# A change to a kernel

A Trainium2 kernel in raw Bass. Each change is traced through the code before it is run; then its result is given, and at the end why.

## The inputs

From the reference program:

~~~python
kernel_name = 'mk_decoder_preln_d1_seqx_r4_1216a4'
~~~

The reference program's inputs, by name, type and shape:

~~~text
x: float32 [4, 1024, 256]
ctx_1024: float32 [4, 77, 256]
L0_attn_Wq: float32 [256, 256]
L0_attn_bq: float32 [256]
L0_attn_Wk: float32 [256, 256]
L0_attn_bk: float32 [256]
L0_attn_Wv: float32 [256, 256]
L0_attn_bv: float32 [256]
L0_attn_Wo: float32 [256, 256]
L0_attn_bo: float32 [256]
L0_attn_orf: float32 [64, 16]
L0_xattn_Wq: float32 [256, 256]
L0_xattn_bq: float32 [256]
L0_xattn_Wk: float32 [256, 256]
L0_xattn_bk: float32 [256]
L0_xattn_Wv: float32 [256, 256]
L0_xattn_bv: float32 [256]
L0_xattn_Wo: float32 [256, 256]
L0_xattn_bo: float32 [256]
L0_ffn_gate_w: float32 [16, 256]
L0_ffn_w_gate_up: float32 [16, 256, 256]
L0_ffn_w_down: float32 [16, 128, 256]
L0_ffn_shared_w_gate: float32 [704, 256]
L0_ffn_shared_w_up: float32 [704, 256]
L0_ffn_shared_w_down: float32 [256, 704]
L0_ffn_shared_gate_w: float32 [1, 256]
~~~

## The kernel

This version passes the check below. Parts that the changes do not touch are left out, as marked.

~~~python
from contextlib import ExitStack
import concourse.bass as bass
from concourse import mybir
F32 = mybir.dt.float32
I32 = mybir.dt.int32
ALU = mybir.AluOpType
ACT = mybir.ActivationFunctionType
AX_X = mybir.AxisListType.X
P = 128
B, L, D = 4, 1024, 256
H, DK, M = 16, 16, 64
SKV = 77
E, FF, SFF = 16, 128, 704
T = B * L // P
TPC = 4
CH = T // TPC
CT = TPC * P
KD = D // P
HV = H * (DK + 1)
HV2 = 2 * (DK + 1)
PAIRS = H // 2
SF = [P] * (SFF // P) + ([SFF % P] if SFF % P else [])
NF = len(SF)
SW = (NF - 1) * P
assert 2 * SF[-1] == P
CB = 5
ST = (2 * T * P + E * (P - 1)) // P
ST = -(-ST // 8) * 8
EW = KD * 2 * FF + D
KEPS = 1e-6
LN_EPS = 1e-5
NCONST = 9
NLATE = 4
def wait(eng, sem, value):
    if not (isinstance(value, int) and value <= 0):
        eng.wait_ge(sem, value)
def decoder_layer(nc, x, ctxT, wqT, bq, wkT, bk, wvT, bv, woT, bo, orfT,
                  xwq, xbq, xwkT, xbk, xwvT, xbv, xwoT, xbo,
                  gwT, wgu, wdn, sgT, suT, sdT, ident_d, tri_d, normblk_d, desc16_d, iota_d, out):
    slots_x = nc.dram_tensor("slots_x", (ST * P, D), F32, kind="Internal").ap()
    slots_y = nc.dram_tensor("slots_y", (ST * P, D), F32, kind="Internal").ap()
    with ExitStack() as ctx:
        def sb(name, shape, dt=F32):
            return ctx.enter_context(nc.sbuf_tensor(name, shape, dt))[tuple(slice(None) for _ in shape)]
        def sem(name):
            return ctx.enter_context(nc.semaphore(name))
        def bank(name):
            return ctx.enter_context(nc.psum_tensor(name, [P, 512], F32))
        X = sb("X", [P, T, D])
        XT = sb("XT", [P, KD, T * P])
        XN3 = sb("XN3", [P, T * D])
        ARENA = sb("ARENA", [P, 12288])
        WA = sb("WA", [P, 4, KD, D])
        XWO = sb("XWO", [P, KD, D])
        VP = sb("VP", [P, B, D])
        GK = sb("GK", [P, KD, B * SKV])
        GQ = sb("GQ", [P, B * SKV])
        KVN = sb("KVN", [P, 2, B * HV])
        SG = sb("SG", [P, KD, SW])
        SU = sb("SU", [P, KD, SW])
        SGU = sb("SGU", [P, KD, P])
        SD = sb("SD", [P, NF, D])
        GW = sb("GW", [P, KD, E + 1])
        R = sb("R", [P, 4 * M])
        IDENT = sb("IDENT", [P, P])
        TRI = sb("TRI", [P, P])
        ONES = sb("ONES", [P, P])
        EPS = sb("EPS", [P, P])
        BQK = sb("BQK", [P, 2, KD])
        XB = sb("XB", [P, 3, KD])
        BVR = sb("BVR", [P, D])
        BOR = sb("BOR", [P, D])
        XBOR = sb("XBOR", [P, D])
        HALF = sb("HALF", [P, 4])
        DEN = sb("DEN", [P, TPC, H])
        REC = sb("REC", [P, TPC, H])
        SMX = sb("SMX", [P, 3, TPC])
        SOFT = sb("SOFT", [P, 3, TPC * SKV])
        PROBT = sb("PROBT", [P, CT])
        LOG = sb("LOG", [P, T, E + 1])
        RW = sb("RW", [P, 2, T])
        SIG = sb("SIG", [P, T])
        SLOT = sb("SLOT", [P, 2, T], I32)
        EID = sb("EID", [P, ST], I32)
        SMALL = sb("SMALL", [P, 12, T])
        DESC = sb("DESC", [P, E])
        IOTA = sb("IOTA", [P, ST])
        lnbuf = [[sb(f"ln{n}_{w}", [P, TPC] + s) for w, s in (("st", [6]), ("mv", [2]), ("ve", []), ("rstd", []))]
                 for n in range(3)]
        KDT = ARENA[:, 0:4096].rearrange("p (b q n) -> p b q n", b=2, q=4)
        QPHI = ARENA[:, 4096:8192].rearrange("p (i n) -> p i n", i=8)
        XBQ = ARENA[:, 11264:11264 + KD * P].rearrange("p (k n) -> p k n", k=KD)
# ... lines 93 to 95 left out
        XN = ARENA[:, 8192:9216].rearrange("p (j d) -> p j d", j=TPC)
        X2T = ARENA[:, 9216:10240].rearrange("p (h n) -> p h n", h=KD)
        AT = ARENA[:, 10240:11264].rearrange("p (h n) -> p h n", h=KD)
        ATT = ARENA[:, 11264:12288].rearrange("p (j d) -> p j d", j=TPC)
        WEXP = ARENA.rearrange("p (e n) -> p e n", e=E)
        VEXT = XN3[:, 0:8 * HV].rearrange("p (b j n) -> p b j n", b=2, j=TPC)
        KPHI = XN3[:, 2176:4224].rearrange("p (b n) -> p b n", b=2)
        n0 = 4224
        CTXT = XN3[:, n0:n0 + 616].rearrange("p (h n) -> p h n", h=KD)
        KT = XN3[:, n0 + 616:n0 + 1232].rearrange("p (h n) -> p h n", h=KD)
        VT = XN3[:, n0 + 1232:n0 + 1848].rearrange("p (h n) -> p h n", h=KD)
        XWQ, XWK, XWV = (XN3[:, n0 + 1848 + 512 * i:n0 + 2360 + 512 * i].rearrange("p (h n) -> p h n", h=KD)
                         for i in range(3))
        VSUM = XN3[:, 7608:7608 + HV]
        XN3T = XN3[:, :].rearrange("p (t d) -> p t d", t=T)
        ZERO = ARENA[:, 4096:6144]
        KVX = KVN[:, 0, :].rearrange("p (b n) -> p b n", b=B)
        NB = KVN[:, 1, :].rearrange("p (b n) -> p b n", b=B)
        HT = [KVN[:, i // 2, 512 * (i % 2):512 * (i % 2) + 512] for i in range(3)]
        SDIF, PEXP, PROB = (SOFT[:, i, :].rearrange("p (j n) -> p j n", j=TPC) for i in range(3))
        WQ, WK, WV, WO = (WA[:, i] for i in range(4))
        spare = WA[:, 1:3].rearrange("p w k n -> p (w k n)")
        KVXB = spare[:, 0:HV]
        GKB = spare[:, 272:272 + KD * 80].rearrange("p (k n) -> p k n", k=KD)
        GQB = spare[:, 432:432 + SKV]
        VPB = spare[:, 512:512 + D]
        SIL = [WA[:, i].rearrange("p k n -> p (k n)") for i in (0, 3)]
        TMP = [ARENA[:, 4096 + 512 * i:4608 + 512 * i] for i in range(5)]
        CUM = [ARENA[:, 6656 + 768 * i:7424 + 768 * i].rearrange("p (t e) -> p t e", e=E) for i in range(2)]
        GE = ARENA[:, 0:ST * E].rearrange("p (s e) -> p s e", e=E)
        XE = XN3[:, 0:1024].rearrange("p (b d) -> p b d", b=4)
        XET = XN3[:, 1024:1536].rearrange("p (b d) -> p b d", b=2)
        ESIL = XN3[:, 1536:1792].rearrange("p (b d) -> p b d", b=2)
        HE = XN3[:, 1792:2048].rearrange("p (b d) -> p b d", b=2)
        HET = XN3[:, 2048:2304].rearrange("p (b d) -> p b d", b=2)
        YE = XN3[:, 2304:3328].rearrange("p (b d) -> p b d", b=4)
        YG = XN3[:, 4096:8192].rearrange("p (b d) -> p b d", b=16)
        pT = [bank("pT0"), bank("pT1")]
        pK = [bank("pK0"), bank("pK1")]
        pF = [bank("pF0"), bank("pF1")]
        pO = [bank("pO0"), bank("pO1")]
        pN = [pK[0], pK[1], pO[0], pO[1]]
        pS = pT[1][:, 0:TPC * 80].rearrange("p (j n) -> p j n", j=TPC)
        pR = pT[0][:, 0:TPC * 32].rearrange("p (j n) -> p j n", j=TPC)
# ... lines 140 to 153 left out
        xbq_rdy = sem("xbq_rdy")
        ln = [[sem(f"ln{n}_{w}") for w in ("st", "mv", "ve", "rstd", "xn")] for n in range(3)]
        xt_save = [sem(f"xt_save{i}") for i in range(2)]
        t1_ps, t1_a, t1_d = sem("t1_ps"), sem("t1_a"), sem("t1_d")
# ... lines 158 to 166 left out
        qf_ps, q_exp = sem("qf_ps"), sem("q_exp")
        kvx_in, xat_in = sem("kvx_in"), sem("xat_in")
        n_ps, n_add, n_rec, att_rdy = sem("n_ps"), sem("n_add"), sem("n_rec"), sem("att_rdy")
        at_ps, at_a, at_d = sem("at_ps"), sem("at_a"), sem("at_d")
        wo_ps, x1 = sem("wo_ps"), sem("x1")
        t2_ps, t2_a, t2_d = sem("t2_ps"), sem("t2_a"), sem("t2_d")
        s_ps, s_add, s_max, s_dif, s_exp, s_step, prob = (sem(n) for n in ("s_ps", "s_add", "s_max", "s_dif", "s_exp", "s_step", "prob"))
        pt_ps, pt_ev = sem("pt_ps"), sem("pt_ev")
        o_ps, x2 = sem("o_ps"), sem("x2")
        t3_ps, t3_a, t3_d = sem("t3_ps"), sem("t3_a"), sem("t3_d")
# ... lines 177 to 191 left out
        def apart(eng):
            eng.sem_inc(passed, 1)
        def tok(a, c):
            return a[bass.ds(c * CT, CT), :].rearrange("(p j) d -> p j d", j=TPC)
        def feat(a):
            return a.rearrange("(k p) n -> p k n", p=P)
        block = ctx.enter_context(nc.Block())
        @block.sync
        def _(sp):
            n = [0] * 4
            for c, s in ((0, ld_x[0]), (1, ld_x[1])):
                sp.dma_start(X[:, TPC * c:TPC * c + TPC, :], tok(x, c)).then_inc(s, 16)
                for dst, src in (((WK, wkT), (WV, wvT)) if c == 0 else ()):
                    sp.dma_start(dst, feat(src)).then_inc(ld_kv, 16)
            for dst, src in ((CTXT, feat(ctxT)), (XWK, feat(xwkT)), (XWV, feat(xwvT)), (XWQ, feat(xwq)), (XWO, feat(xwoT))):
                sp.dma_start(dst, src).then_inc(ld_ctx, 16)
            for c in range(2, CH):
                sp.dma_start(X[:, TPC * c:TPC * c + TPC, :], tok(x, c)).then_inc(ld_x[2], 16)
            for dst, src in ((WQ, wqT), (WO, woT)):
                sp.dma_start(dst, feat(src)).then_inc(ld_attn, 16)
            for dst, src in ((SG, feat(sgT)[:, :, 0:SW]), (SU, feat(suT)[:, :, 0:SW]), (GW, feat(gwT)),
                             (SGU[:, :, 0:SF[-1]], feat(sgT)[:, :, SW:SFF]), (SGU[:, :, SF[-1]:P], feat(suT)[:, :, SW:SFF]),
                             (SD[:, 0:NF - 1, :], feat(sdT[0:(NF - 1) * P, :])), (SD[0:SF[-1], NF - 1, :], sdT[(NF - 1) * P:SFF, :])):
                sp.dma_start(dst, src).then_inc(ld_ffn, 16)
            sp.wait_ge(cleared, 7)
            flat = slots_x.rearrange("(p r) d -> p (r d)", p=P)
            per = ST * D // 10
            def zero(i):
                sp.dma_start(flat[:, bass.ds(i * per, per)], ZERO[:, 0:per]).then_inc(zeroed, 16)
            def save(c, src, rdy_a, rdy_d, n, s):
                sp.wait_ge(rdy_a, n)
                sp.wait_ge(rdy_d, n)
                sp.dma_start(XT[:, :, bass.ds(c * CT, CT)], src).then_inc(s, 16)
            zero(0)
            zero(1)
            with sp.Fori(0, B) as b:
                for i in range(2):
                    save(2 * b + i, X1T[:, i], t1_a, t1_d, 2 * b + i + 1, xt_save[i])
                    zero(2 * b + i + 2)
            with sp.Fori(0, CH) as d:
                sp.wait_ge(ln[2][4], TPC * (d + 1))
                sp.dma_start(XN3T[:, bass.ds(TPC * d, TPC), :], XN3C).then_inc(xt_save[1], 16)
# ... lines 234 to 242 left out
            def load(s, k):
                wait(sp, e_t, s - 3)
                sp.dma_start(XE[:, k % 4, :], slots_x[bass.ds(s * P, P), :]).then_inc(xe_in[k % 4], 16)
            def store(s, k):
                sp.wait_ge(e_yev, s + 1)
                sp.dma_start(slots_y[bass.ds(s * P, P), :], YE[:, k % 4, :]).then_inc(ye_out[k % 4], 16)
            for s in range(8):
                load(s, s)
            with sp.Fori(1, ST // 8) as g:
                for k in range(8):
                    load(8 * g + k, k)
# ... lines 254 to 262 left out
        def _(pool):
# ... lines 264 to 268 left out
            pool.memset(KVN[:, 0, :], 0.0).then_inc(cleared, 1)
            pool.memset(ZERO, 0.0).then_inc(cleared, 1)
            def rstd(c, n):
                _, mv, ve, rs = lnbuf[n]
                _, s_mv, s_ve, s_rstd, _ = ln[n]
                pool.wait_ge(s_mv, TPC * (c + 1))
                apart(pool)
                pool.tensor_scalar(ve[:, :], mv[:, :, 1], LN_EPS, None, ALU.add).then_inc(s_ve, 1)
                pool.wait_ge(s_ve, c + 1)
                pool.tensor_tensor(rs[:, :], ve[:, :], HALF[:, :], ALU.pow).then_inc(s_rstd, 1)
            pool.wait_ge(cleared, 2)
            def values_sum(c, par):
                pool.wait_ge(v_ev, 2 * c + 2)
                wait(pool, eps_ps, c)
                apart(pool)
                pool.tensor_tensor(VSUM, VEXT[:, par, 0, :], VEXT[:, par, 1, :], ALU.add).then_inc(v_sum, 1)
                for j in range(2, TPC):
                    pool.wait_ge(v_sum, 3 * c + j - 1)
                    pool.tensor_tensor(VSUM, VSUM, VEXT[:, par, j, :], ALU.add).then_inc(v_sum, 1)
            rstd(0, 0)
            pool.wait_ge(cleared, 7)
            with pool.Fori(0, B - 1) as b:
                for i in range(2):
                    rstd(2 * b + i + 1, 0)
                    values_sum(2 * b + i, i)
            rstd(CH - 1, 0)
            values_sum(CH - 2, 0)
            values_sum(CH - 1, 1)
            pool.wait_ge(ln[0][4], TPC * CH)
            pool.wait_ge(ld_late, 16 * NLATE)
            with pool.Fori(0, CH) as c:
                xc = X[:, bass.ds(TPC * c, TPC), :]
                pool.tensor_tensor(xc, xc, BOR[:, None, :].to_broadcast((P, TPC, D)), ALU.add).then_inc(bo_in, 1)
            def attn_state(c):
                wait(pool, n_ps, TPC * c)
                apart(pool)
                pool.tensor_copy(KVXB, KVX[:, c // 2, :]).then_inc(kvx_in, 1)
            def ctx_products(d):
                wait(pool, o_ps, 2 * d)
                apart(pool)
                pool.tensor_copy(GKB[:, :, 0:SKV], GK[:, :, bass.ds((d // 2) * SKV, SKV)]).then_inc(xat_in, 1)
                pool.tensor_copy(GQB, GQ[:, bass.ds((d // 2) * SKV, SKV)]).then_inc(xat_in, 1)
                pool.tensor_copy(VPB[0:SKV, :], VP[0:SKV, d // 2, :]).then_inc(xat_in, 1)
            pool.wait_ge(nb_ev, B)
            attn_state(0)
            rstd(0, 1)
            with pool.Fori(1, CH) as c:
                attn_state(c)
                ctx_products(c - 1)
                rstd(c - 1, 2)
                rstd(c, 1)
            ctx_products(CH - 1)
            rstd(CH - 1, 2)
            pool.wait_ge(slots_rdy, 1)
            pool.wait_ge(zeroed, 160)
            pool.wait_ge(xt_save[1], 16 * (B + CH))
            for t in range(T):
                for j in range(2):
                    pool.indirect_dma_start(slots_x, bass.IndirectOffsetOnAxis(ap=SLOT[:, j, t:t + 1], axis=0),
                                            XN3T[:, t, :], None).then_inc(sc, 16)
            for k in range(4):
                pool.wait_ge(ye_out[k], 16 * (ST // 4))
            for t in range(T):
                if t >= 8:
                    pool.wait_ge(comb, t - 7)
                for j in range(2):
                    k = 2 * (t % 8) + j
                    pool.indirect_dma_start(YG[:, k, :], None, slots_y,
                                            bass.IndirectOffsetOnAxis(ap=SLOT[:, j, t:t + 1], axis=0)).then_inc(yg_in[k], 16)
        @block.scalar
        def _(act):
            with nc.allow_non_contiguous_dma(reason="a few hundred bias values"):
                for dst, src in ((IDENT[:, :], ident_d),
                                 (BQK[:, 0, :], bq.rearrange("(k p) -> p k", p=P)), (BQK[:, 1, :], bk.rearrange("(k p) -> p k", p=P)),
                                 (BVR[:, :], bv[None, :].to_broadcast((P, D))),
                                 (XB[:, 0, :], xbq.rearrange("(k p) -> p k", p=P)), (XB[:, 1, :], xbk.rearrange("(k p) -> p k", p=P)),
                                 (XB[:, 2, :], xbv.rearrange("(k p) -> p k", p=P)),
                                 (XBOR[:, :], xbo[None, :].to_broadcast((P, D)))):
                    act.dma_start(dst, src).then_inc(ld_const, 16)
                act.wait_ge(cleared, 1)
                act.dma_start(R[64:128, :], normblk_d).then_inc(ld_const, 16)
                for h in range(4):
                    act.dma_start(R[DK * h:DK * h + DK, M * h:M * h + M], orfT).then_inc(orf_in, 16)
                for dst, src in ((BOR[:, :], bo[None, :].to_broadcast((P, D))), (TRI[:, :], tri_d),
                                 (DESC[:, :], desc16_d.to_broadcast((P, E))), (IOTA[:, :], iota_d.to_broadcast((P, ST)))):
                    act.dma_start(dst, src).then_inc(ld_late, 16)
            def exp_k(c, j, par):
                for half in range(2):
                    n = TPC * c + j
                    act.wait_ge(kf_ps, 2 * n + half + 1)
                    if half == 0:
                        wait(act, kv_ps, n - 1)
                    act.activation(KPHI[:, j % 2, 512 * half:512 * half + 512], pF[half][:, :], ACT.Exp).then_inc(k_exp, 1)
            def square(c, dst, bias, ps, lin, sq, qs=range(4)):
                for q in qs:
                    if q < 2:
                        act.wait_ge(lin, 2 * c + q + 1)
                        act.activation(dst[64:128, q, :], dst[0:64, q, :], ACT.Square).then_inc(sq, 1)
                    else:
                        r = 64 * (q % 2)
                        act.wait_ge(ps, 2 * c + 2)
                        act.activation(dst[0:64, q, :], pK[1][r:r + 64, :], ACT.Identity, bias=bias[r:r + 64, 1:2])
                        act.activation(dst[64:128, q, :], pK[1][r:r + 64, :], ACT.Square, bias=bias[r:r + 64, 1:2]).then_inc(sq, 1)
            def front(c, par):
                act.wait_ge(t1_ps, 2 * c + 1)
                wait(act, xt_save[par], 16 * ((c - par) // 2))
                act.copy(X1T[:, par, 0, :], pT[0][:, :]).then_inc(t1_a, 1)
            def body1(c, d, par):
                if d is not None:
                    exp_k(d, 0, 1 - par)
                if c is not None:
                    front(c, par)
                if d is not None:
                    exp_k(d, 1, 1 - par)
                if c is not None:
                    square(c, KDT[:, par], BQK[:, 1], k_ps, k_lin, k_sq)
                if d is not None:
                    exp_k(d, 2, 1 - par)
                    exp_k(d, 3, 1 - par)
            act.wait_ge(ld_const, 16 * NCONST)
            body1(0, None, 0)
            body1(1, 0, 1)
            with act.Fori(1, B) as b:
                body1(2 * b, 2 * b - 1, 0)
                body1(2 * b + 1, 2 * b, 1)
            body1(None, CH - 1, 0)
            def exp_q(c, lo, hi):
                for i in range(lo, hi):
                    act.wait_ge(qf_ps, 8 * c + i + 1)
                    act.activation(QPHI[:, i, :], pF[i % 2][:, :], ACT.Exp).then_inc(q_exp, 1)
            def body2(c, d, e):
# ... lines 400 to 403 left out
                if d is not None:
                    act.wait_ge(t2_ps, 2 * d + 1)
                    act.copy(X2T[:, 0, :], pT[0][:, :]).then_inc(t2_a, 1)
                if c is not None:
                    exp_q(c, 5, 8)
# ... lines 409 to 415 left out
                if d is not None:
                    act.wait_ge(pt_ps, d + 1)
                    act.copy(PROBT[0:SKV, :], pT[0][0:SKV, :]).then_inc(pt_ev, 1)
                if c is not None:
                    act.wait_ge(at_ps, 2 * c + 1)
# ... lines 421 to 423 left out
            body2(1, 0, None)
            with act.Fori(1, B) as b:
                body2(2 * b, 2 * b - 1, 2 * b - 2)
                body2(2 * b + 1, 2 * b, 2 * b - 1)
            def silu(u, f):
                i = NF * u + f
                act.wait_ge(g_ps, i + 1)
                wait(act, h_rdy, i - 1)
                act.activation(SIL[f % 2][P - SF[f]:P, :], pK[f % 2][0:SF[f], :], ACT.Silu).then_inc(silu_rdy, 1)
            def shared(u):
                for f in range(NF):
                    silu(u, f)
            def copy_x3(e, bank):
                act.wait_ge(t3_ps, 2 * e + 1)
                act.wait_ge(xt_save[0], 16 * (B + e))
                act.copy(X3T[:, 0, :], bank[:, :]).then_inc(t3_a, 1)
# ... lines 440 to 442 left out
            act.wait_ge(t2_ps, 2 * d + 1)
            act.copy(X2T[:, 0, :], pT[0][:, :]).then_inc(t2_a, 1)
            silu(0, 1)
            act.wait_ge(s_dif, d + 1)
            act.activation(PEXP, SDIF, ACT.Exp, scale=float(D) ** -0.5).then_inc(s_exp, 1)
            silu(0, 2)
            act.wait_ge(pt_ps, d + 1)
            act.copy(PROBT[0:SKV, :], pT[0][0:SKV, :]).then_inc(pt_ev, 1)
            silu(0, 3)
            copy_x3(d, pT[0])
# ... lines 453 to 456 left out
            silu(0, 5)
            with act.Fori(1, CB) as u:
                shared(u)
            def copy_xt(s, k):
                act.wait_ge(e_t, s + 1)
                wait(act, e_gu, s - 1)
                act.copy(XET[:, k % 2, :], pT[k % 2][:, 0:D]).then_inc(e_tev, 1)
            def silu_e(s, k):
                act.wait_ge(e_gu, s + 1)
                wait(act, e_h, s - 1)
                act.activation(ESIL[:, k % 2, :], pK[k % 2][:, 0:FF], ACT.Silu).then_inc(e_silu, 1)
            def copy_y(s, k, n):
                act.wait_ge(e_dn, s + 1)
                wait(act, ye_out[k % 4], 16 * n)
                act.copy(YE[:, k % 4, :], pO[k % 2][:, 0:D]).then_inc(e_yev, 1)
            for s in range(8):
                copy_xt(s, s)
                if s >= 1:
                    silu_e(s - 1, s - 1)
                if s >= 3:
                    copy_y(s - 3, s - 3, (s - 3) // 4)
            with act.Fori(1, ST // 8) as g:
                for k in range(8):
                    copy_xt(8 * g + k, k)
# ... lines 481 to 483 left out
            for s in range(ST - 3, ST):
                copy_y(s, s, s // 4)
            with act.Fori(CB, CH) as u:
                shared(u)
        @block.tensor
        def _(pe):
            def mm(out_, lhsT, rhs, start=True, stop=True, **kw):
                return pe.matmul(out_, lhsT, rhs, start=start, stop=stop, **kw)
            def project(dst, w, src, m):
                for k in range(KD):
                    last = mm(dst[:, 0:src[k].shape[-1]], w[:, k, m * P:m * P + P], src[k], start=(k == 0), stop=(k == KD - 1))
                return last
            def t1(c):
                pe.wait_ge(ln[0][4], TPC * (c + 1))
                wait(pe, v_ev, 2 * c)
                for h in range(KD):
                    for j in range(TPC):
                        last = pe.transpose(pT[h][:, j * P:j * P + P], XN[:, j, h * P:h * P + P], IDENT[:, :])
                    last.then_inc(t1_ps, 1)
            def k_proj(c, par):
                pe.wait_ge(t1_a, c + 1)
                pe.wait_ge(t1_d, c + 1)
                for m in range(KD):
                    project(pK[m][:, :], WK, [X1T[:, par, k, :] for k in range(KD)], m).then_inc(k_ps, 1)
            def v_proj(c, par, half):
                for j in (2 * half, 2 * half + 1):
                    for k in range(KD):
                        last = mm(pT[j // 2][:, D * (j % 2):D * (j % 2) + D], X1T[:, par, k, j * P:j * P + P], WV[:, k, :],
                                  start=(k == 0), stop=(k == KD - 1))
                    if j % 2:
                        last.then_inc(v_ps, 1)
            def k_feat(c, j, par):
                for half in range(2):
                    n = TPC * c + j
                    if j == 0:
                        pe.wait_ge(k_sq, 4 * c + 2 * half + 2)
                    wait(pe, k_exp, 2 * n - 1 + half)
                    for q in range(2):
                        last = mm(pF[half][:, 256 * q:256 * q + 256], KDT[:, par, 2 * half + q, j * P:j * P + P], R[:, :])
                    last.then_inc(kf_ps, 1)
            def kv(c, j, par):
                n = TPC * c + j
                if j == 0:
                    pe.wait_ge(v_ev, 2 * c + 2)
                first = j == 0 and par == 0
                if first:
                    wait(pe, kv_ev, c)
                pe.wait_ge(k_exp, 2 * n + 2)
                if j == 0:
                    pe.wait_ge(v_sum, 3 * c + 3)
                    mm(pO[0][:, 0:HV], EPS[:, :], VSUM, start=first, stop=False, skip_group_check=True).then_inc(eps_ps, 1)
                for p in range(PAIRS):
                    last = mm(pO[0][:, HV2 * p:HV2 * p + HV2], KPHI[:, j % 2, P * p:P * p + P],
                              VEXT[:, par, j, HV2 * p:HV2 * p + HV2], start=False, stop=(j == TPC - 1 and par == 1 and p == PAIRS - 1),
                              skip_group_check=True)
                last.then_inc(kv_ps, 1)
            def body1(c, d, par):
# ... lines 541 to 562 left out
            pe.wait_ge(ld_kv, 16 * 2)
            body1(0, None, 0)
            pe.wait_ge(ld_ctx, 16 * 5)
            pe.wait_ge(v_ev, 2)
            pe.wait_ge(k_sq, 4)
            W2 = B * SKV
            for m in range(KD):
                project(pT[m][:, 0:W2], XWK, [CTXT[:, 0, :], CTXT[:, 1, :]], m).then_inc(prep_ps, 1)
            for m in range(KD):
                project(pK[m][:, 0:W2], XWV, [CTXT[:, 0, :], CTXT[:, 1, :]], m).then_inc(prep_ps, 1)
            pe.wait_ge(prep_ev, 2)
            pe.wait_ge(xbq_rdy, 1)
            for m in range(KD):
                project(pF[m][:, 0:W2], XWQ, [KT[:, 0, :], KT[:, 1, :]], m).then_inc(prep_ps, 1)
            for k in range(KD):
                last = mm(pO[0][:, 0:W2], XBQ[:, k, :], KT[:, k, :], start=(k == 0), stop=(k == KD - 1))
            last.then_inc(prep_ps, 1)
            pe.wait_ge(prep_ev, 4)
            for b in range(B):
                dst = (pT[b // 2])[0:SKV, D * (b % 2):D * (b % 2) + D]
                for k in range(KD):
                    last = mm(dst, VT[:, k, b * SKV:b * SKV + SKV], XWO[:, k, :], start=(k == 0), stop=(k == KD - 1))
                last.then_inc(prep_ps, 1)
            pe.wait_ge(prep_ev, 11)
            pe.wait_ge(r_ready, 1)
            body1(1, 0, 1)
            with pe.Fori(1, B) as b:
                body1(2 * b, 2 * b - 1, 0)
                body1(2 * b + 1, 2 * b, 1)
            body1(None, CH - 1, 0)
            def q_proj(c):
                for m in range(KD):
                    project(pK[m][:, :], WQ, [XT[:, k, bass.ds(c * CT, CT)] for k in range(KD)], m).then_inc(q_ps, 1)
            def q_feat(c, lo, hi):
                for i in range(lo, hi):
                    pe.wait_ge(q_sq, 4 * c + i // 2 + 1)
                    if i < 2:
                        wait(pe, (t3_a, t3_d)[i], c - 2)
                    if i >= 2:
                        pe.wait_ge(q_exp, 8 * c + i - 1)
                    mm(pF[i % 2][:, :], R[:, P * (i % 2):P * (i % 2) + P], KDT[:, 0, i // 2, :]).then_inc(qf_ps, 1)
            def num(c, p):
                if p == 0:
                    pe.wait_ge(kvx_in, c + 1)
                    pe.wait_ge(q_sq, 4 * c + 4)
                pe.wait_ge(q_exp, 8 * c + p + 1)
                for j in (2, 3, 0, 1):
                    last = mm(pN[j][:, HV2 * p:HV2 * p + HV2], QPHI[:, p, j * P:j * P + P], KVXB[:, HV2 * p:HV2 * p + HV2])
                    if p == PAIRS - 1:
                        last.then_inc(n_ps, 1)
            def transpose_chunk(src, ps):
                for h in range(KD):
                    for j in range(TPC):
                        last = pe.transpose(pT[h][:, j * P:j * P + P], src(j, h), IDENT[:, :])
                    last.then_inc(ps, 1)
            def att_t(c):
                pe.wait_ge(att_rdy, c + 1)
                transpose_chunk(lambda j, h: ATT[:, j, h * P:h * P + P], at_ps)
            def wo(c, d):
                pe.wait_ge(at_a, c + 1)
                pe.wait_ge(at_d, c + 1)
                if d is not None:
                    pe.wait_ge(x2, 2 * d + 2)
                for j in range(TPC):
                    for k in range(KD):
                        last = mm(pO[j // 2][:, D * (j % 2):D * (j % 2) + D], AT[:, k, j * P:j * P + P], WO[:, k, :],
                                  start=(k == 0), stop=(k == KD - 1))
                    if j % 2:
                        last.then_inc(wo_ps, 1)
            def t2(d):
                pe.wait_ge(ln[1][4], TPC * (d + 1))
                wait(pe, r_ev, d)
                transpose_chunk(lambda j, h: XN[:, j, h * P:h * P + P], t2_ps)
            def scores(d, j):
                if j == 0:
                    pe.wait_ge(t2_a, d + 1)
                    pe.wait_ge(t2_d, d + 1)
                    pe.wait_ge(xat_in, 3 * (d + 1))
                for k in range(KD):
                    last = mm(pS[:, j, 0:SKV], X2T[:, k, j * P:j * P + P], GKB[:, k, 0:SKV], start=(k == 0), stop=(k == KD - 1))
                if j == TPC - 1:
                    last.then_inc(s_ps, 1)
            def prob_t(d):
                pe.wait_ge(prob, d + 1)
                for j in range(TPC):
                    last = pe.transpose(pT[0][0:SKV, j * P:j * P + P], PROB[:, j, :], IDENT[:, :])
                last.then_inc(pt_ps, 1)
            def out_x(c, d):
                pe.wait_ge(pt_ev, d + 1)
                if c is not None:
                    pe.wait_ge(n_add, 8 * c + 4)
                for j in range(TPC):
                    dst = pO[j // 2][:, D * (j % 2):D * (j % 2) + D]
                    for k in range(KD):
                        mm(dst, X2T[:, k, j * P:j * P + P], XWO[:, k, :], start=(k == 0), stop=False)
                    last = mm(dst, PROBT[0:SKV, j * P:j * P + P], VPB[0:SKV, :], start=False)
                    if j % 2:
                        last.then_inc(o_ps, 1)
            def t3(c, e, h, bank=pF):
                pe.wait_ge(ln[2][4], TPC * (e + 1))
                if c is not None:
                    pe.wait_ge(q_exp, 8 * c + 7 + h)
                for j in range(TPC):
                    last = pe.transpose(bank[h][:, j * P:j * P + P], XN3C[:, j, h * P:h * P + P], IDENT[:, :])
                last.then_inc(t3_ps, 1)
            def router(d):
                pe.wait_ge(t3_a, d + 1)
                pe.wait_ge(t3_d, d + 1)
                pe.wait_ge(r_ev, d + 1)
                for j in range(TPC):
                    for k in range(KD):
                        last = mm(pR[:, j, 0:E + 1], X3T[:, k, j * P:j * P + P], GW[:, k, :],
                                  start=(k == 0), stop=(k == KD - 1))
                last.then_inc(r_ps, 1)
            def body2(c, d, e):
                if c is not None:
                    q_feat(c, 2, 4)
                for p in range(PAIRS):
                    if c is not None:
                        num(c, p)
                        if p < 4:
                            q_feat(c, p + 4, p + 5)
                    if d is not None and p == 0:
                        t2(d)
                    if d is not None and p in (1, 2, 3, 4):
                        scores(d, p - 1)
                    if e is not None and p >= PAIRS - 2:
                        t3(c, e, p - (PAIRS - 2))
                if d is not None:
                    prob_t(d)
                    out_x(c, d)
                more = not (isinstance(c, int) and c == CH - 1)
                att_t(c)
                if more:
                    q_proj(c + 1)
                wo(c, d)
                if more:
                    q_feat(c + 1, 0, 2)
                if e is not None:
                    router(e)
            pe.wait_ge(ld_attn, 16 * 2)
            pe.wait_ge(xt_save[0], 16)
            q_proj(0)
            pe.wait_ge(kv_ev, 2 * B)
            banks = (pT[0], pT[1], pO[1], pT[0])
            for b in range(B):
                if b == B - 1:
                    pe.wait_ge(nb_ev, 1)
                mm(banks[b][:, 0:HV], EPS[:, :], KVX[:, b, :]).then_inc(nb_ps, 1)
            q_feat(0, 0, 2)
            pe.wait_ge(nb_ev, B)
            for i in range(2):
                pe.wait_ge(xt_save[i], 16 * B)
            body2(0, None, None)
            pe.wait_ge(ld_ffn, 16 * 7)
            body2(1, 0, None)
            with pe.Fori(1, B - 1) as b:
                body2(2 * b, 2 * b - 1, 2 * b - 2)
                body2(2 * b + 1, 2 * b, 2 * b - 1)
            for c in range(CH - 2, CH):
                body2(c, c - 1, c - 2)
            def gate_up(u, f):
                i = NF * u + f
                wait(pe, h_rdy, i - 1)
                src = [XT[:, k, bass.ds(u * CT, CT)] for k in range(KD)]
                if f == NF - 1:
                    project(pK[f % 2], SGU, src, 0).then_inc(g_ps, 1)
                else:
                    project(pK[f % 2], SG, src, f).then_inc(g_ps, 1)
                    project(pF[f % 2], SU, src, f).then_inc(u_ps, 1)
            def down(u, f):
                i = NF * u + f
                pe.wait_ge(h_rdy, i + 1)
                if f == 0:
                    wait(pe, s_res, TPC * u)
                for j in range(TPC):
                    last = mm(pO[j // 2][:, D * (j % 2):D * (j % 2) + D], HT[f % 3][0:SF[f], j * P:j * P + P], SD[0:SF[f], f, :],
                              start=(f == 0 and j % 2 == 0), stop=(f == NF - 1 and j % 2 == 1), skip_group_check=True)
                last.then_inc(d_ps, 1)
            def counts():
                pe.wait_ge(mask_rdy, 1)
                mm(pT[0][:, :], TRI[:, :], TMP[4])
                mm(pT[1][:, :], ONES[:, :], TMP[4]).then_inc(rt_ps, 1)
            def shared(u):
                gate_up(u, 0)
                for f in range(1, NF):
                    gate_up(u, f)
                    if isinstance(u, int) and u == 1 and f == 4:
                        counts()
                    down(u, f - 1)
                down(u, NF - 1)
            d = CH - 1
            pe.wait_ge(xt_save[0], 16 * (B + d - 1))
            for h in range(KD):
                t3(d, d - 1, h)
            pe.wait_ge(t3_a, d)
            pe.wait_ge(t3_d, d)
# ... lines 760 to 774 left out
            for h in range(KD):
                t3(None, d, h, pT)
            gate_up(0, 4)
            down(0, 3)
# ... lines 779 to 784 left out
            pe.wait_ge(xt_save[0], 16 * (B + CH))
            with pe.Fori(2, CB) as u:
                shared(u)
            pe.wait_ge(ld_exp, 16 * 3)
            pe.wait_ge(s_res, TPC * CB)
            pe.wait_ge(eid_rdy, 1)
            def experts_of(first, n):
                return nc.values_load_multi_w_load_instructions(
                    EID[0:1, bass.ds(first, n)], engines=[mybir.EngineType.PE], min_val=0, max_val=(E - 1) * EW,
                    skip_runtime_bounds_check_because="a count of at most E experts, held to E - 1, times EW")[1]
            def tx(s, k, n):
                pe.wait_ge(xe_in[k % 4], 16 * (n + 1))
                wait(pe, e_tev, s - 1)
                for h in range(KD):
                    last = pe.transpose(pT[k % 2][:, h * P:h * P + P], XE[:, k % 4, h * P:h * P + P], IDENT[:, :])
                last.then_inc(e_t, 1)
            def gu(s, k, w):
                pe.wait_ge(e_tev, s + 1)
                wait(pe, e_h, s - 1)
                for h in range(KD):
                    last = mm(pK[k % 2][:, 0:2 * FF], XET[:, k % 2, h * P:h * P + P], ARENA[:, bass.ds(w + h * 2 * FF, 2 * FF)],
                              start=(h == 0), stop=(h == KD - 1))
                last.then_inc(e_gu, 1)
            def th(s, k):
                pe.wait_ge(e_h, s + 1)
                wait(pe, e_htev, s - 1)
                pe.transpose(pF[k % 2][:, 0:P], HE[:, k % 2, :], IDENT[:, :]).then_inc(e_ht, 1)
            def dn(s, k, w):
                pe.wait_ge(e_htev, s + 1)
                wait(pe, e_yev, s - 1)
                mm(pO[k % 2][:, 0:D], HET[:, k % 2, :], ARENA[:, bass.ds(w + KD * 2 * FF, D)]).then_inc(e_dn, 1)
            w = experts_of(0, 8)
            for s in range(8):
# ... lines 818 to 822 left out
                if s >= 3:
                    dn(s - 3, s - 3, w[s - 3])
            with pe.Fori(1, ST // 8) as g:
                w = experts_of(8 * g - 4, 12)
                for k in range(8):
# ... lines 828 to 838 left out
            pe.wait_ge(e_yev, ST)
            with pe.Fori(CB, CH) as u:
                shared(u)
        @block.vector
        def _(dve):
            def stats(c, n):
                st, mv = lnbuf[n][0], lnbuf[n][1]
                for j in range(TPC):
                    dve.bn_stats(st[:, j, :], X[:, TPC * c + j, :]).then_inc(ln[n][0], 1)
                dve.wait_ge(ln[n][0], TPC * (c + 1))
                apart(dve)
                for j in range(TPC):
                    dve.bn_aggr(mv[:, j, :], st[:, j, :]).then_inc(ln[n][1], 1)
            def normalize(c, n, dst):
                mv, rs = lnbuf[n][1], lnbuf[n][3]
                dve.wait_ge(ln[n][3], c + 1)
                for j in range(TPC):
                    dve.tensor_scalar(dst(j), X[:, TPC * c + j, :], mv[:, j, 0:1], rs[:, j:j + 1],
                                      ALU.subtract, ALU.mult).then_inc(ln[n][4], 1)
            def linear(c, dst, bias, ps, lin):
                for q in range(2):
                    r = 64 * q
                    dve.wait_ge(ps, 2 * c + 1)
                    dve.tensor_scalar(dst[0:64, q, :], pK[0][r:r + 64, :], bias[r:r + 64, 0:1], None, ALU.add).then_inc(lin, 1)
            def body1(c, d, par):
                if c is not None:
                    dve.wait_ge(t1_ps, 2 * c + 2)
                    wait(dve, xt_save[par], 16 * ((c - par) // 2))
                    dve.tensor_copy(X1T[:, par, 1, :], pT[1][:, :]).then_inc(t1_d, 1)
                    if d is not None:
                        wait(dve, kf_ps, 8 * d)
                    linear(c, KDT[:, par], BQK[:, 1], k_ps, k_lin)
                    if d is not None:
                        wait(dve, kv_ps, TPC * d)
                    more = not (isinstance(c, int) and c == CH - 1)
                    if more:
                        stats(c + 1, 0)
                    for i in range(2):
                        if i == 1 and more:
                            normalize(c + 1, 0, lambda j: XN[:, j, :])
                        dve.wait_ge(v_ps, 2 * c + i + 1)
                        dve.tensor_tensor(
# ... lines 881 to 883 left out
                            ALU.add).then_inc(v_ev, 1)
                if d is not None and par == 0:
                    dve.wait_ge(kv_ps, TPC * (d + 1))
                    b = (d - 1) // 2
                    state = pO[0][:, 0:HV].rearrange("p (q e) -> p q e", q=PAIRS)
                    kvx = KVX[:, b, :].rearrange("p (q e) -> p q e", q=PAIRS)
                    dve.tensor_copy(kvx[0:64, :, 0:DK + 1], state[0:64, :, 0:DK + 1]).then_inc(kv_ev, 1)
# ... lines 891 to 911 left out
            dve.wait_ge(prep_ps, 7)
            dve.tensor_copy(GQ[:, :], pO[0][:, 0:W2]).then_inc(prep_ev, 1)
            for b in range(B):
                dve.wait_ge(prep_ps, 8 + (b | 1))
# ... lines 916 to 925 left out
            def sums(c):
                nb = NB[:, c // 2, :].rearrange("p (h e) -> p h e", h=H)
                for j in (2, 3, 0, 1):
                    dve.wait_ge(n_ps, TPC * c + (j + 2) % 4 + 1)
                    ns = pN[j][:, 0:HV].rearrange("p (h e) -> p h e", h=H)
                    dve.tensor_tensor(DEN[:, j, :], ns[:, :, DK], nb[:, :, DK], ALU.add).then_inc(n_add, 1)
                    dve.tensor_tensor(ATT[:, j, :].rearrange("p (h e) -> p h e", h=H), ns[:, :, 0:DK], nb[:, :, 0:DK],
                                      ALU.add).then_inc(n_add, 1)
            def divide(c):
                dve.wait_ge(n_add, 8 * c + 8)
                dve.reciprocal(REC[:, :, :], DEN[:, :, :]).then_inc(n_rec, 1)
                dve.wait_ge(n_rec, c + 1)
                att = ATT.rearrange("p j (h e) -> p j h e", h=H)
                dve.tensor_tensor(att, att, REC[:, :, :, None].to_broadcast((P, TPC, H, DK)), ALU.mult).then_inc(att_rdy, 1)
            def residual(c, ps, done):
                for i in range(2):
                    dve.wait_ge(ps, 2 * c + i + 1)
                    xc = X[:, bass.ds(TPC * c + 2 * i, 2), :]
                    dve.tensor_tensor(xc, pO[i][:, :].rearrange("p (j d) -> p j d", j=2), xc, ALU.add).then_inc(done, 1)
            def softmax(d):
                dve.wait_ge(s_ps, d + 1)
                dve.wait_ge(xat_in, 3 * (d + 1))
                dve.tensor_tensor(SDIF, pS[:, :, 0:SKV], GQB[:, None, :].to_broadcast((P, TPC, SKV)), ALU.add).then_inc(s_add, 1)
                dve.wait_ge(s_add, d + 1)
                dve.tensor_reduce(SMX[:, 0, :], SDIF, AX_X, ALU.max).then_inc(s_max, 1)
# ... lines 951 to 960 left out
            def body2(c, d, e):
                if d is not None:
                    normalize(d, 1, lambda j: XN[:, j, :])
                    dve.wait_ge(t2_ps, 2 * d + 2)
                    dve.tensor_copy(X2T[:, 1, :], pT[1][:, :]).then_inc(t2_d, 1)
                    softmax(d)
                if c is not None:
# ... lines 968 to 991 left out
                if c is not None:
                    dve.wait_ge(x1, 2 * c + 2)
                    apart(dve)
                    stats(c, 1)
# ... lines 996 to 999 left out
            for b in range(B):
                dve.wait_ge(nb_ps, b + 1)
                dve.tensor_copy(NB[:, b, :], (pT[0], pT[1], pO[1], pT[0])[b][:, 0:HV]).then_inc(nb_ev, 1)
            dve.memset(LOG[:, :, :], 0.0).then_inc(r_ev, 1)
            dve.wait_ge(r_ev, 1)
# ... lines 1005 to 1011 left out
            def hid(u, f):
                i = NF * u + f
                up = pF[f % 2]
                if f < NF - 1:
                    dve.wait_ge(u_ps, (NF - 1) * u + f + 1)
                else:
                    up = pK[f % 2]
                dve.wait_ge(silu_rdy, i + 1)
                wait(dve, d_ps, i - 2)
                dve.tensor_tensor(HT[f % 3][0:SF[f], :], SIL[f % 2][P - SF[f]:P, :], up[P - SF[f]:P, :], ALU.mult).then_inc(h_rdy, 1)
            def shared_out(u):
                dve.wait_ge(d_ps, NF * u + NF)
                for j in range(TPC):
                    t = TPC * u + j
                    dve.scalar_tensor_tensor(X[:, t, :], pO[j // 2][:, D * (j % 2):D * (j % 2) + D], SIG[:, bass.ds(t, 1)],
                                             X[:, t, :], ALU.mult, ALU.add).then_inc(s_res, 1)
            def shared(u):
                for f in range(NF):
                    hid(u, f)
                shared_out(u)
            steps = [0]
            def step(ins):
                steps[0] += 1
                ins.then_inc(rt, 1)
                dve.wait_ge(rt, steps[0])
            def te(i):
                return TMP[i].rearrange("p (t e) -> p t e", e=E)
            def over_e(a):
                return a[:, :, None].to_broadcast((P, T, E))
            MX, SUM, RSUM, M1, M2, PK1, PK2 = (SMALL[:, i, :] for i in range(7))
            desc = DESC[:, None, :].to_broadcast((P, T, E))
            def less_max():
                dve.wait_ge(r_ev, CH + 1)
                step(dve.tensor_reduce(MX, LOG[:, :, 0:E], AX_X, ALU.max))
                dve.tensor_tensor(te(0), LOG[:, :, 0:E], over_e(MX), ALU.subtract).then_inc(probe_max, 1)
            def gates_and_probabilities():
                dve.wait_ge(rt_a, 2)
                step(dve.tensor_scalar(SIG[:, :], SIG[:, :], 1.0, None, ALU.add))
                step(dve.reciprocal(SIG[:, :], SIG[:, :]))
                step(dve.tensor_reduce(SUM, te(1), AX_X, ALU.add))
                step(dve.reciprocal(RSUM, SUM))
                step(dve.tensor_tensor(te(2), te(1), over_e(RSUM), ALU.mult))
            def first_choice():
                step(dve.tensor_reduce(M1, te(2), AX_X, ALU.max))
                step(dve.tensor_tensor(te(0), te(2), over_e(M1), ALU.is_equal))
                step(dve.tensor_tensor(te(0), te(0), desc, ALU.mult))
                step(dve.tensor_reduce(PK1, te(0), AX_X, ALU.max))
                step(dve.tensor_tensor(te(1), desc, over_e(PK1), ALU.is_equal))
                step(dve.scalar_tensor_tensor(te(3), te(1), -4.0, te(2), ALU.mult, ALU.add))
            def second_choice():
                step(dve.tensor_reduce(M2, te(3), AX_X, ALU.max))
                step(dve.tensor_tensor(te(0), te(3), over_e(M2), ALU.is_equal))
                step(dve.tensor_tensor(te(0), te(0), desc, ALU.mult))
                step(dve.tensor_reduce(PK2, te(0), AX_X, ALU.max))
                step(dve.tensor_tensor(te(2), desc, over_e(PK2), ALU.is_equal))
                dve.tensor_tensor(te(4), te(1), te(2), ALU.add).then_inc(mask_rdy, 1)
            def weights():
                step(dve.tensor_tensor(SUM, M1, M2, ALU.add))
                step(dve.reciprocal(RSUM, SUM))
                step(dve.tensor_tensor(RW[:, 0, :], M1, RSUM, ALU.mult))
                step(dve.tensor_tensor(RW[:, 1, :], M2, RSUM, ALU.mult))
                step(dve.memset(CUM[0][:, 0:16, :], 0.0))
                step(dve.memset(CUM[1][:, 0:16, :], 0.0))
                step(dve.memset(TMP[3][:, 64:128], 0.0))
            tot = CUM[1]
            def running_counts():
                dve.wait_ge(rt_ps, 1)
                step(dve.tensor_copy(CUM[0][:, 16:48, :], pT[1][:, :].rearrange("p (t e) -> p t e", e=E)))
                for i in range(5):
                    a, b = CUM[i % 2], CUM[(i + 1) % 2]
                    step(dve.tensor_tensor(b[:, 16:48, :], a[:, 16:48, :], a[:, 16 - (1 << i):48 - (1 << i), :], ALU.add))
            end = [TMP[3][:, 64:88], TMP[3][:, 96:120]]
            def first_slots():
                cnt = TMP[3].bitcast(I32)
                step(dve.tensor_scalar(cnt[:, 0:E], tot[:, 47, :], float(P - 1), None, ALU.add))
                step(dve.tensor_scalar(cnt[:, E:2 * E], cnt[:, 0:E], 7, None, ALU.logical_shift_right))
                step(dve.tensor_copy(end[0][:, 8:24], cnt[:, E:2 * E]))
                step(dve.tensor_copy(TMP[3][:, 32:48], cnt[:, E:2 * E]))
                for i in range(4):
                    a, b = end[i % 2], end[(i + 1) % 2]
                    step(dve.tensor_tensor(b[:, 8:24], a[:, 8:24], a[:, 8 - (1 << i):24 - (1 << i)], ALU.add))
                step(dve.tensor_tensor(TMP[3][:, 128:144], end[0][:, 8:24], TMP[3][:, 32:48], ALU.subtract))
                step(dve.tensor_scalar(TMP[3][:, 144:160], TMP[3][:, 128:144], float(P), None, ALU.mult))
            def slots():
                step(dve.tensor_tensor(te(4), tot[:, 15:47, :], pT[0][:, :].rearrange("p (t e) -> p t e", e=E), ALU.add))
                step(dve.tensor_tensor(te(4), te(4), TMP[3][:, None, 144:160].to_broadcast((P, T, E)), ALU.add))
                for j in range(2):
                    step(dve.tensor_tensor(te(0), te(1 + j), te(4), ALU.mult))
                    step(dve.tensor_reduce(SMALL[:, 7 + j, :], te(0), AX_X, ALU.add))
                step(dve.tensor_copy(SLOT[:, 0, :], SMALL[:, 7, :]))
                dve.tensor_copy(SLOT[:, 1, :], SMALL[:, 8, :]).then_inc(slots_rdy, 1)
            def tile_experts():
                ends = end[0][:, None, 8:24].to_broadcast((P, ST, E))
                step(dve.tensor_tensor(GE, IOTA[:, :, None].to_broadcast((P, ST, E)), ends, ALU.is_ge))
                step(dve.tensor_reduce(TMP[0][:, 0:ST], GE, AX_X, ALU.add))
                dve.tensor_scalar(EID[:, :], TMP[0][:, 0:ST], float(E - 1), float(EW), ALU.min, ALU.mult).then_inc(eid_rdy, 1)
            def copy_x3(e, bank):
                dve.wait_ge(t3_ps, 2 * e + 2)
                dve.wait_ge(xt_save[0], 16 * (B + e))
                dve.tensor_copy(X3T[:, 1, :], bank[:, :]).then_inc(t3_d, 1)
            def logits(e):
                dve.wait_ge(r_ps, e + 1)
                dve.tensor_copy(LOG[:, TPC * e:TPC * e + TPC, :], pR[:, :, 0:E + 1]).then_inc(r_ev, 1)
# ... lines 1115 to 1119 left out
            dve.wait_ge(t2_ps, 2 * d + 2)
            dve.tensor_copy(X2T[:, 1, :], pT[1][:, :]).then_inc(t2_d, 1)
            hid(0, 1)
            softmax(d)
# ... lines 1124 to 1149 left out
            def hidden(s, k):
                dve.wait_ge(e_silu, s + 1)
                wait(dve, e_ht, s - 1)
                dve.tensor_tensor(HE[:, k % 2, :], ESIL[:, k % 2, :], pK[k % 2][:, FF:2 * FF], ALU.mult).then_inc(e_h, 1)
            def copy_ht(s, k):
                dve.wait_ge(e_ht, s + 1)
                wait(dve, e_dn, s - 1)
                dve.tensor_copy(HET[:, k % 2, :], pF[k % 2][:, 0:P]).then_inc(e_htev, 1)
            hidden(0, 0)
# ... lines 1159 to 1166 left out
            def combine(t):
                for j in range(2):
                    k = 2 * (t % 8) + j
                    dve.wait_ge(yg_in[k], 16 * (t // 8 + 1))
                    if j:
                        dve.wait_ge(comb1, t + 1)
                    dve.scalar_tensor_tensor(X[:, t, :], YG[:, k, :], RW[:, j, t:t + 1], X[:, t, :],
                                             ALU.mult, ALU.add).then_inc(comb if j else comb1, 1)
# ... lines 1175 to 1187 left out
_OUTS = [((B, L, D), "float32")]
def kernel(**inputs):
# ... lines 1190 to 1211 left out
    args = [nc.dram_tensor(k, v.shape, mb.dt.from_np(v.dtype), kind="ExternalInput").ap() for k, v in arrays.items()]
    shape, dtype = _OUTS[0]
    o = nc.dram_tensor("out_0", (B * L, D), mb.dt.from_np(np.dtype(dtype)), kind="ExternalOutput").ap()
# ... lines 1215 to 1218 left out
~~~

## The check

Each version is built for the chip and then run in the instruction-level simulator with its race detector on. The run must end, and the outputs must be finite and agree with the reference within bounds. A version can fail by a data race, a semaphore race, a deadlock, NaN or inf, wrong values, a read of memory that it has not written, or a refusal by the build. The simulator fills memory that was never written with NaN and refuses most reads of bytes that still belong to an earlier tile. The race detector takes semaphore waits and drains, with what follows from them, as order. Queue order serves between TensorE's matmuls and transposes, except in the row-tile case below; on another engine it does not order a compute instruction's write after an earlier compute instruction's read, whatever the distance. It also counts as data races, when nothing orders them, two engines on one PSUM bank and 32-partition quadrant, reads included; two matmuls from different row tiles of one tiling mode into one bank and quadrant; and two Pool instructions in which different Q7 cores both read or both write the same 16 partitions, the cores being counted from each operand's start partition. A wait on an engine's compute instruction covers its earlier compute instructions. Most reads of SBUF or PSUM bytes last written under another tensor's name are refused, padding included.

## Change 1, to the kernel above

~~~diff
--- before.py
+++ after.py
@@ -311,12 +311,16 @@
                 pool.tensor_copy(VPB[0:SKV, :], VP[0:SKV, d // 2, :]).then_inc(xat_in, 1)
             pool.wait_ge(nb_ev, B)
             attn_state(0)
+            attn_state(1)
             rstd(0, 1)
-            with pool.Fori(1, CH) as c:
-                attn_state(c)
-                ctx_products(c - 1)
+            ctx_products(0)
+            with pool.Fori(1, CH - 1) as c:
+                attn_state(c + 1)
                 rstd(c - 1, 2)
                 rstd(c, 1)
+                ctx_products(c)
+            rstd(CH - 2, 2)
+            rstd(CH - 1, 1)
             ctx_products(CH - 1)
             rstd(CH - 1, 2)
             pool.wait_ge(slots_rdy, 1)
@@ -605,6 +609,7 @@
                 if p == 0:
                     pe.wait_ge(kvx_in, c + 1)
                     pe.wait_ge(q_sq, 4 * c + 4)
+                    wait(pe, x1, 2 * c)
                 pe.wait_ge(q_exp, 8 * c + p + 1)
                 for j in (2, 3, 0, 1):
                     last = mm(pN[j][:, HV2 * p:HV2 * p + HV2], QPHI[:, p, j * P:j * P + P], KVXB[:, HV2 * p:HV2 * p + HV2])
@@ -648,14 +653,18 @@
                     last = pe.transpose(pT[0][0:SKV, j * P:j * P + P], PROB[:, j, :], IDENT[:, :])
                 last.then_inc(pt_ps, 1)
             def out_x(c, d):
+                if c is not None:
+                    pe.wait_ge(n_add, 8 * c + 4)
+                def dst(j):
+                    return pO[j // 2][:, D * (j % 2):D * (j % 2) + D]
+                for j in range(TPC):
+                    for k in range(KD):
+                        mm(dst(j), X2T[:, k, j * P:j * P + P], XWO[:, k, :], start=(k == 0 and j % 2 == 0), stop=False,
+                           skip_group_check=True)
                 pe.wait_ge(pt_ev, d + 1)
-                if c is not None:
-                    pe.wait_ge(n_add, 8 * c + 4)
                 for j in range(TPC):
-                    dst = pO[j // 2][:, D * (j % 2):D * (j % 2) + D]
-                    for k in range(KD):
-                        mm(dst, X2T[:, k, j * P:j * P + P], XWO[:, k, :], start=(k == 0), stop=False)
-                    last = mm(dst, PROBT[0:SKV, j * P:j * P + P], VPB[0:SKV, :], start=False)
+                    last = mm(dst(j), PROBT[0:SKV, j * P:j * P + P], VPB[0:SKV, :], start=False, stop=(j % 2 == 1),
+                              skip_group_check=True)
                     if j % 2:
                         last.then_inc(o_ps, 1)
             def t3(c, e, h, bank=pF):
@@ -686,10 +695,13 @@
                         t2(d)
                     if d is not None and p in (1, 2, 3, 4):
                         scores(d, p - 1)
-                    if e is not None and p >= PAIRS - 2:
-                        t3(c, e, p - (PAIRS - 2))
+                    if e is not None and p == PAIRS - 2:
+                        t3(c, e, 0)
                 if d is not None:
                     prob_t(d)
+                if e is not None:
+                    t3(c, e, 1)
+                if d is not None:
                     out_x(c, d)
                 more = not (isinstance(c, int) and c == CH - 1)
                 att_t(c)
~~~

### Trace

1. The diff, hunk by hunk.
- Pool: `attn_state(1)` and `ctx_products(0)` move before the loop; the loop runs 1 to CH-2 with `attn_state(c + 1)` first and `ctx_products(c)` last; `rstd(CH - 2, 2)` and `rstd(CH - 1, 1)` follow. Touches KVXB, GKB, GQB, VPB; n_ps, kvx_in, o_ps, xat_in, ln[1], ln[2].
- `num`: adds `wait(pe, x1, 2 * c)` at p == 0. Touches pN = pK[0], pK[1], pO[0], pO[1].
- `out_x`: all X2T matmuls first, `start` only at k == 0 and even j; the `pt_ev` wait moves down; PROBT matmuls last. Touches pO[0], pO[1], o_ps.
- PE `body2`: `t3(c, e, 1)` moves from p = 7 to between `prob_t` and `out_x`. Touches pF[1], t3_ps.

2. Constants. T = 32, CH = 8, PAIRS = 8. n_ps rises by 4 per chunk at `num(c, 7)`; o_ps by 2 per `out_x`; t3_ps by 2 per chunk. PE runs `body2(c, c-1, c-2)`, in the order `num(c, 0..7)` with `t2(d)`, `scores(d)`, `t3(c, e, 0)` inside, then `prob_t(d)`, `t3(c, e, 1)`, `out_x(c, d)`, `att_t(c)`, `wo(c, d)`. The DVE and ACT `body2` and `softmax` are partly left out.

3. New pool order. A0, A1, R1(0), C0; trip c = 1: A2, R2(0), R1(1), C1; trip 2: A3, R2(1), R1(2), C2; trip 6: A7, R2(5), R1(6), C6; then R2(6), R1(7), C7, R2(7). (A = `attn_state`, C = `ctx_products`, Rn = `rstd(., n)`.) Each of A0..A7, C0..C7, R1(0..7), R2(0..7) occurs once and in rising order, so kvx_in ends at 8, xat_in at 24, and the `s_ve` waits `c + 1` match.

4. Does the earlier `attn_state` overwrite KVXB under a reader? `wait(pool, n_ps, TPC * c)`: A1 waits n_ps >= 4, the end of `num(0, 7)`; A7 waits 28, the end of `num(6, 7)`. `num(c, 0)` waits `kvx_in >= c + 1`. Both directions are closed. Index `c // 2` with argument 7 gives 3, inside B = 4.

5. Does C(d) overwrite GKB, GQB, VPB under a reader? `wait(pool, o_ps, 2 * d)`: C1 waits 2, the end of `out_x(1, 0)`, which follows `scores(0)` on PE and, through `prob` and `pt_ev`, the softmax read of GQB. C0 has no o_ps wait. Its targets are views of `WA[:, 1:3]`, the old WK and WV, read by PE in phase 1; `pool.wait_ge(nb_ev, B)` follows `nb_ps` matmuls issued after those reads, and A1's n_ps wait stands before C0 too. Readers wait `xat_in >= 3 * (d + 1)`. Closed.

6. Can the pool order form a cycle? Each pool step against its producer and its first consumer:
- A1 needs `num(0, 7)`, which needs only kvx_in >= 1 and Q features. R1(0) then needs `stats(0, 1)` after `x1 >= 2`, end of body 0; `t2(0)` in body 1 consumes it. C0 feeds `scores(0, 0)`.
- A2 needs `num(1, 7)`. In body 1 that lies after `t2(0)` (R1(0)) and `scores(0)` (C0), both earlier on pool; e is None there.
- R2(0) needs LN-3 stats of chunk 0 after x2 of chunk 0, after `out_x(1, 0)`; consumed by `t3(2, 0, 0)` in body 2.
- R1(1) needs `wo(1, 0)`, which waits `x2 >= 2`; C1 needs o_ps >= 2. All lie in body 1.
- A3 needs `num(2, 7)`, preceded by `t2(1)`, `scores(1)`, `t3(2, 0, 0)`: R1(1), C1, R2(0), all earlier on pool.
- Last trip: A7 needs `num(6, 7)`, depending on R1(5), C5, R2(4) of trip 5. R2(6), R1(7), C7 (o_ps >= 14, `out_x(7, 6)`) are produced in body 7.
For each c the pool items R2(c-1), R1(c) keep their old relative order; A(c+1) needs only `num(c, 7)`, earlier than what R2(c-1) needs. No cycle shows in the printed lines.

7. The added x1 wait. `num(c, 0)` waits x1 >= 2c: `residual(c - 1, wo_ps, x1)` after `wo(c - 1)`, earlier on PE. For c = 0 the helper skips it; for c = 7 it is 14, within 16. In the `Fori`, 2c >= 4. It orders the writes to pO[0], pO[1] after the DVE reads of them. Why the passing code lacked it does not matter to safety: it only adds order, and DVE reaches that residual before `normalize(d, 1)`, which `t2(d)` awaits in the same body.

8. Accumulation in `out_x`. The Trainium skill, page "PSUM — Partial Sum Buffer", states that a `first_mm` matmul clears the written-bits over the whole bank on the quadrants it writes, and that later groups on disjoint columns may omit it and overwrite. Bank pO[0]: j = 0, k = 0 starts, clearing all 512 columns on 128 partitions, and writes 0:256; k = 1 adds. j = 1, k = 0 finds columns 256:512 clear and overwrites; k = 1 adds. pO[1] likewise with j = 2, 3. Does any start fall on these banks before the PROBT matmuls? Only `pe.wait_ge(pt_ev, d + 1)` lies between, so each PROBT matmul adds onto set bits. Output M is 128 tokens; K = 77 from partition 0. The sums equal the old ones.

9. Who last used pO before the X2T matmuls, now that `pt_ev` no longer precedes them? `num` writes pN[2], pN[3] = pO[0], pO[1] (PE order), and `sums(c)` reads j = 2, 3 first, giving n_add 8c+1..8c+4; `pe.wait_ge(n_add, 8 * c + 4)` still heads the function. X2T is covered by `t2_a` and `t2_d >= d + 1` in `scores(d, 0)`, earlier on PE. PROBT is read only after the `pt_ev` wait. o_ps fires at j = 1 after the last write to pO[0]; DVE reads pO[0] while PE writes pO[1], another bank.

10. The tail call for d = 7 is in left-out lines, with the shared-expert calls interleaved. If c is None there, the n_add wait is absent. The printed ordering into it: `t2_ps` for d = 7 follows `ln[1][4] >= 32`, hence `stats(7, 1)`, hence `x1 >= 16`, the last DVE read of pO from `wo(7)`; `prob_t` waits `prob`, covering earlier DVE work. The dropped lead wait adds only ACT's work up to the copy out of pT[0], which touches no pO bank.

11. The moved `t3(c, e, 1)`. It keeps `ln[2][4] >= TPC * (e + 1)` and `q_exp >= 8 * c + 8`, so pF[1] is free of the last Exp. t3_ps order stays h = 0 then 1 (c = 2: values 1, 2). The next writer of pF[1], `q_feat(c + 1, 0, 2)` at i = 1, waits `t3_d >= c - 1` = e + 1. Could DVE wait for t3_ps >= 2e + 2 before finishing softmax(d)? The printed DVE `body2` calls `softmax(d)` in its first block, ahead of the omitted lines. `out_x` now needs t3 issued, not copied; its n_add wait depends on `sums(c)`, and t3(1) precedes it either way. ACT waits only for 2e + 1, unmoved.

12. Weighing. No new memory, engine or operand form. No fault certain or possible follows from the printed lines. The riskiest new access is the early X2T matmul into pO, closed by `pe.wait_ge(n_add, 8 * c + 4)`; next is the start-less j = 1 group, closed by the j = 0 start. Residual doubt lies in the omitted DVE ordering and the tail. The version is expected to pass.

Verdict before the run: it passes the check (chance of passing: 82 in 100).

### Result

The version passed the check.

## Why change 1 passed

A near version failed with a data race:

~~~text
PsumBankConflict: PSUM bank conflict (core 0): PE WRITE(pO0) and the earlier DVE READ(pO0) both use PSUM bank 6, partitions 0-31, and nothing orders them: the earlier instruction is DVE instruction #178 and engine PE is only synchronized with DVE instructions through #177.
Prior Instruction I-4535 : DVE TensorTensor wait:S[wo_ps]>=1 out=[dt.float32@X_set:[[8192, 128], [1, 512]]] in=[dt.float32@pO0_set:[[512, 128], [1, 512]], dt.float32@X_set:[[8192, 128], [1, 512]]] op=AluOpType.add  update:S[x1]++1
[cut]
~~~

From that version to this one:

~~~diff
--- before.py
+++ after.py
@@ -610,4 +610,5 @@
                     pe.wait_ge(kvx_in, c + 1)
                     pe.wait_ge(q_sq, 4 * c + 4)
+                    wait(pe, x1, 2 * c)
                 pe.wait_ge(q_exp, 8 * c + p + 1)
                 for j in (2, 3, 0, 1):
~~~

The tightest place is the first write into `pO[0]` in body c. In the passing order `num(c, 0)` wrote pN[2] = `pO[0]` only after `pe.wait_ge(kvx_in, c + 1)`. On pool, `attn_state(1)` stood after `rstd(0, 1)`, which waits on `stats(0, 1)`, and DVE issues that after `dve.wait_ge(x1, 2 * c + 2)`. That chain ordered the matmul after `residual`'s read of `pO[0]`.

The change puts `attn_state(1)` before `rstd(0, 1)`, and `attn_state(c + 1)` before `rstd(c, 1)`, so kvx_in no longer carries that order. `t2(d)`, which waits on `normalize`, comes after `num(c, 0)`, too late to help.

`wait(pe, x1, 2 * c)` restores it: for c = 1, x1 >= 2 covers both reads of `residual(0, wo_ps, x1)`. The near version lacks this line. Its message names the DVE read of pO0 waiting `wo_ps >= 1`, I-4535, DVE #178, with PE synchronized only through #177. The printed part of the message does not show the PE writer. In the code, the first PE write to `pO[0]` after `wo(0, None)` is `num(1, 0)` at j = 2; the `q_feat` calls between them write only `pF`.

The rule comes from the message and the check: two engines on one bank and quadrant need a semaphore order. The Trainium skill, page "PSUM — Partial Sum Buffer", states that such overlap raises PSUM_COLLISION and spoils data. The chip was not run.

The trace in hindsight. Step 7 holds the deciding line and counts it right (x1 >= 14 at c = 7). It treats the wait as extra order and dismisses "why the passing code lacked it", missing that steps 3 and 4's earlier `attn_state` removed the kvx_in chain that protected `pO[0]`. Step 6 holds: what R2(6), R1(7) and C7 wait for follows from `out_x(7, 6)` and `wo(7, 6)` in body 7. It looks only for cycles, not for orders that the move dropped. Step 12 names the n_add wait as riskiest; it omits the x1 wait, without which the near run fails. Steps 10 and 11 rested on left-out lines; the pass settles them for the simulator.

To carry over. When a producer step such as `attn_state` is moved earlier on its queue, list the orders its semaphore carried through the waits it used to follow, and check that each PSUM write gated by it still waits for the last reader of that bank.
